# A change to a kernel

A Trainium2 kernel in raw Bass. Each change is traced through the code before it is run; then its result is given, and at the end why.

## The inputs

The reference program's inputs, by name, type and shape:

~~~text
L0_attn_x: float32 [8, 256, 128]
L0_attn_Wqa: float32 [128, 64]
L0_attn_Wqb: float32 [64, 128]
L0_attn_Wkva: float32 [128, 32]
L0_attn_Wkvb: float32 [32, 64]
L0_attn_Wout: float32 [128, 128]
L0_attn_bout: float32 [128]
L0_ffn_wqkv: float32 [2, 128, 1536]
L0_ffn_q_scale: float32 [2, 64]
L0_ffn_k_scale: float32 [2, 64]
L0_ffn_wo: float32 [2, 512, 128]
L0_ffn_ln_g: float32 [2, 128]
L0_ffn_ln_b: float32 [2, 128]
L0_ffn_w1: float32 [2, 128, 682]
L0_ffn_b1: float32 [2, 682]
L0_ffn_w2: float32 [2, 341, 128]
L0_ffn_b2: float32 [2, 128]
~~~

## The kernel

This version passes the check below. Parts that the changes do not touch are left out, as marked.

~~~python
import numpy as np
import concourse.bass as bass
from concourse import mybir
from contextlib import ExitStack
FP32 = mybir.dt.float32
BF16 = mybir.dt.bfloat16
ALU = mybir.AluOpType
ACT = mybir.ActivationFunctionType
AX = mybir.AxisListType
PARTS = 128
BATCH, SEQ, DIM = 8, 256, 128
TILES = SEQ // PARTS
# ... lines 13 to 16 left out
A_QK = A_HEADS + A_KV
A_SCALE = A_D ** -0.5
SPLIT = 3
A_STACK = SPLIT * SPLIT * A_D
DEPTH, HEADS, HD = 2, 8, 64
WINDOW = 64
INNER = HEADS * HD
PAIRS = HEADS // 2
QK_SCALE = 8.0
HID = int(DIM * 4 * 2 / 3)
HCH = [(c, min(PARTS, HID - c)) for c in range(0, HID, PARTS)]
# ... lines 28 to 33 left out
C_ID = 0
C_MA = C_ID + PARTS
# ... lines 36 to 41 left out
def shape_constants():
# ... lines 43 to 49 left out
    q1, k1 = q + PARTS, np.arange(B1K)[None, :] + WINDOW
# ... lines 51 to 64 left out
    scale = base[None, :] ** ((t - f(SEQ // 2)) / f(WINDOW // 2))[:, None]
# ... lines 66 to 71 left out
ONE = 1
class Own:
    def __init__(self, eng, sem, per):
        self.eng, self.sem, self.per, self.n, self.base = eng, sem, per, 0, 0
    def begin(self, index):
        self.base, self.n = index * self.per, 0
    def end(self):
        assert self.n == self.per, (self.sem.name, self.n, self.per)
# ... lines 80 to 83 left out
def build_program(nc, a, out):
    ctx = ExitStack()
    with ctx:
        def sb(name, shape, dt=FP32):
            return ctx.enter_context(nc.sbuf_tensor(name, shape, dt))
# ... lines 89 to 93 left out
        ident = const[:, C_ID:C_MA]
# ... lines 95 to 103 left out
        x_all = sb("x_all", [PARTS, BATCH, TILES, DIM])
        xT = sb("xT", [PARTS, BATCH, SEQ])
# ... lines 106 to 120 left out
        xnT = sb("xnT", [PARTS, SEQ])
# ... lines 122 to 127 left out
        qkT_a = sb("qkT_a", [A_STACK, A_QK, SEQ], BF16)
        p_a = sb("p_a", [PARTS, A_HEADS, PARTS + SEQ])
# ... lines 130 to 133 left out
        pT_a = sb("pT_a", [PARTS, 4, PARTS + SEQ])
        o_a = sb("o_a", [PARTS, TILES, DIM])
        oT_a = sb("oT_a", [PARTS, SEQ])
# ... lines 137 to 142 left out
        wqkv = sb("wqkv", [PARTS, 3 * INNER])
        wo = sb("wo", [PARTS, PAIRS, DIM])
        scales = sb("scales", [PARTS, 2, HD])
        tab_c = sb("tab_c", [PARTS, TILES, 2, HD])
        tab_s = sb("tab_s", [PARTS, TILES, 2, HD])
        hT = sb("hT", [PARTS, SEQ])
# ... lines 149 to 166 stand in the diff
        w2 = sb("w2", [PARTS, NCH, DIM])
        b1 = sb("b1", [PARTS, 2, NCH])
        b2 = sb("b2", [PARTS, 1])
        ln_g = sb("ln_g", [PARTS, 1])
        ln_b = sb("ln_b", [PARTS, 1])
        hTf = sb("hTf", [PARTS, 2, SEQ])
# ... lines 173 to 190 left out
        def S(name):
            if name not in names:
                names[name] = sem(name)
            return names[name]
# ... lines 195 to 200 left out
        USES_A = [(0, 0, 8), (1, 0, 4), (1, 4, 4), (0, 8, 8), (1, 8, 4), (1, 12, 4)]
# ... lines 202 to 207 left out
        def p_slice_a(qt, h):
            return p_a[:, h, 0:PARTS] if qt == 0 else p_a[:, h, PARTS:PARTS + SEQ]
        USES_B = [(0, (0, 2, 4, 6)), (0, (1, 3, 5, 7)), (1, (0, 2)), (1, (1, 3)), (1, (4, 6)), (1, (5, 7))]
        NUB = len(USES_B)
        sc_b = [full(2), full(3), full(4)]
        pj = bank[0]
        pt_b = [full(5), full(6)]
# ... lines 215 to 222 stand in the diff
        @block.sync
        def _(e):
            e.dma_start(const[:, :], a["consts"]).then_inc(ld_c, 16)
            e.dma_start(x_all[:, 0, :, :], a["L0_attn_x"][0].rearrange("(t p) d -> p t d", p=PARTS)).then_inc(ld_x0, 16)
            e.dma_start(wqa[:, :], a["L0_attn_Wqa"]).then_inc(ld_w, 16)
# ... lines 228 to 232 left out
            e.dma_start(x_all[:, 1:BATCH, :, :],
                        a["L0_attn_x"][1:BATCH].rearrange("b (t p) d -> p b t d", p=PARTS)).then_inc(ld_x, 16)
            with e.Fori(0, DEPTH) as l:
                e.wait_ge(S("b_y"), ONE + l * BATCH)
                plain(e)
                one = bass.ds(l, 1)
                e.dma_start(wqkv[:, :], a["L0_ffn_wqkv"][one, :, :].rearrange("o p n -> p (o n)")).then_inc(ld_att, 16)
                e.dma_start(wo[:, :, :], a["L0_ffn_wo"][one, :, :].rearrange("o (c p) n -> p (o c) n", p=PARTS)).then_inc(ld_att, 16)
                e.dma_start(scales[:, 0, :], a["L0_ffn_q_scale"][one, :].broadcast_to([PARTS, HD])).then_inc(ld_att, 16)
                e.dma_start(scales[:, 1, :], a["L0_ffn_k_scale"][one, :].broadcast_to([PARTS, HD])).then_inc(ld_att, 16)
                e.wait_ge(S("f_x"), ONE + l * GROUPS)
                plain(e)
                e.dma_start(w1[:, :], a["L0_ffn_w1"][one, :, :].rearrange("o p n -> p (o n)")).then_inc(ld_ffn, 16)
                w2l = a["L0_ffn_w2"][one, :, :]
                b1l = a["L0_ffn_b1"][one, :]
                for c, (h0, n) in enumerate(HCH):
                    e.dma_start(w2[0:n, c, :], w2l[:, h0:h0 + n, :].rearrange("o p n -> (o p) n")).then_inc(ld_ffn, 16)
                    for half in range(2):
                        col = half * HID + h0
                        e.dma_start(b1[0:n, half, c:c + 1], b1l[:, col:col + n].rearrange("o p -> p o")).then_inc(ld_ffn, 16)
                e.dma_start(b2[:, :], a["L0_ffn_b2"][one, :].rearrange("o p -> p o")).then_inc(ld_ffn, 16)
                e.dma_start(ln_g[:, :], a["L0_ffn_ln_g"][one, :].rearrange("o p -> p o")).then_inc(ld_ffn, 16)
                e.dma_start(ln_b[:, :], a["L0_ffn_ln_b"][one, :].rearrange("o p -> p o")).then_inc(ld_ffn, 16)
            with e.Fori(0, GROUPS) as g:
# ... lines 257 to 262 left out
        def _(t):
            for name in ("a_xnT a_qkv a_st a_sc a_pT a_pv a_oT a_y a_h0T b_qk b_vp b_trT b_sc b_pT b_pv b_y f_h f_ty f_up "
# ... lines 265 to 268 left out
            t.transpose(full(0)[0:A_QL, 0:PARTS], wqa[:, :], ident)
            t.transpose(full(0)[0:A_KVL, PARTS:2 * PARTS], wkva[:, :], ident).then_inc(S("w_t"), 1)
# ... lines 271 to 274 left out
            def a_norm_t(b, first=False):
                t.wait_ge(S("a_xn"), ONE + b + 1)
                if not first:
                    t.wait_ge(S("a_h0T_out"), ONE + b - 1)
                for n in range(TILES):
                    m = t.transpose(misc_a[:, n * PARTS:(n + 1) * PARTS], xn[:, n, :], ident)
# ... lines 281 to 287 left out
            def a_stack_t(b):
                t.wait_ge(S("a_stack"), ONE + b + 1)
                k = 0
                for n in range(TILES):
                    for h0 in range(0, A_QK, 8):
                        hs = min(8, A_QK - h0)
# ... lines 294 to 298 left out
                        dst = pt_a[k % 2].bitcast(BF16)
# ... lines 300 to 304 left out
            def a_scores(b, u):
                qt, h0, nh = USES_A[u]
# ... lines 307 to 310 left out
                dst = sc_a[u % 2]
                per = 512 // keys_a(qt)
                mask = mask_a0 if qt == 0 else mask_a1
                for half in range(2):
                    m = t.matmul(dst[:, half * 512:half * 512 + 512], ident_h[:, :],
                                 mask[:, :, :].rearrange("p a b -> p (a b)") if qt == 0 else
                                 mask[:, :, :, :].rearrange("p a c b -> p (a c b)"), start=True, stop=False,
                                 skip_group_check=True)
                    for i in range(per):
                        h = h0 + half * per + i
                        c = half * 512 + i * keys_a(qt)
                        m = t.matmul(dst[:, c:c + keys_a(qt)], qkT_a[:, h, qt * PARTS:(qt + 1) * PARTS],
                                     qkT_a[:, A_HEADS + h // A_GROUP, 0:keys_a(qt)], start=False, stop=True,
                                     skip_group_check=True)
                m.then_inc(S("a_sc"), 1)
            def a_turn_p(b, h):
# ... lines 327 to 335 left out
                dst = pt_a[h % 2]
# ... lines 337 to 339 left out
            def a_values(b, h):
# ... lines 341 to 346 left out
                for qt in range(TILES):
                    for kb in range(qt + 1):
                        blk = qt + kb
                        m = t.matmul(ov_a[:, qt * DIM + h * A_D:qt * DIM + (h + 1) * A_D],
                                     pT_a[:, h % 4, blk * PARTS:(blk + 1) * PARTS],
                                     v_a[:, kb, kv * A_D:(kv + 1) * A_D], start=(kb == 0), stop=(kb == qt))
                m.then_inc(S("a_pv"), 1)
            def a_out(b, more):
                t.wait_ge(S("a_o"), ONE + b + 1)
                if more:
# ... lines 357 to 359 left out
                for n in range(TILES):
                    m = t.transpose(misc_a[:, n * PARTS:(n + 1) * PARTS], o_a[:, n, :], ident)
# ... lines 362 to 367 left out
            def a_h0(b):
                t.wait_ge(S("a_h0"), ONE + b + 1)
                for n in range(TILES):
                    m = t.transpose(misc_a[:, n * PARTS:(n + 1) * PARTS], z_a[:, n, :], ident)
                m.then_inc(S("a_h0T"), 1)
            def a_body(b, more):
                a_scores(b, 0)
                a_scores(b, 1)
                if more:
# ... lines 377 to 379 left out
                if more:
# ... lines 381 to 394 left out
                if more:
                    a_stack_t(b + 1)
                a_out(b, more)
                a_h0(b)
            t.wait_ge(S("w_ready"), 2)
            a_norm_t(0, first=True)
            a_proj(0)
            a_stack_t(0)
            with t.Fori(0, BATCH - 1) as b:
                a_body(b, True)
            a_body(BATCH - 1, False)
            def b_proj(i, n):
                if n == 0:
                    t.wait_ge(S("b_hT"), ONE + 2 * i + 2)
                    t.wait_ge(S("b_trT_out"), ONE + 4 * i)
                else:
                    t.wait_ge(S("b_rot"), ONE + 2 * i + 1)
                for c in range(2):
                    m = t.matmul(pj[:, c * INNER:(c + 1) * INNER], hT[:, n * PARTS:(n + 1) * PARTS],
                                 wqkv[:, c * INNER:(c + 1) * INNER], start=True, stop=True)
                m.then_inc(S("b_qk"), 1)
            def b_v(i):
                t.wait_ge(S("b_rot"), ONE + 2 * i + 2)
                for n in range(TILES):
# ... lines 419 to 462 stand in the diff
                    t.wait_ge(S("b_x"), ONE + i)
                if p == 2:
                    t.wait_ge(S("b_o"), ONE + 2 * i + 1)
                for kb in range(2):
                    q0 = kb * PARTS
                    for k in range(2):
# ... lines 469 to 475 stand in the diff
                t.wait_ge(S("b_o"), ONE + 2 * i + 2)
# ... lines 477 to 502 stand in the diff
                for n in range(GT):
                    m = t.transpose(lnf[0][:, n * PARTS:(n + 1) * PARTS], hTf[:, n // TILES, (n % TILES) * PARTS:(n % TILES + 1) * PARTS], ident)
                m.then_inc(S("f_h"), 1)
            def f_back_t(i):
                t.wait_ge(S("f_y"), ONE + i + 1)
                t.wait_ge(S("f_yT"), ONE + i)
                for n in range(GT):
                    m = t.transpose(lnf[1][:, n * PARTS:(n + 1) * PARTS], yf[:, n, :], ident)
                m.then_inc(S("f_ty"), 1)
            def f_up(i, c):
                if c == 0:
                    t.wait_ge(S("f_yT"), ONE + i + 1)
                h0, n = HCH[c]
# ... lines 516 to 520 left out
                for half in range(2):
                    col = (1 - half) * HID + h0
                    m = t.matmul(up[half][c % 2][0:n, :], w1[:, col:col + n], yfT[:, :], start=True, stop=True)
                    m.then_inc(S("f_up"), 1)
            def f_down(i, c):
                h0, n = HCH[c]
# ... lines 527 to 532 left out
            def f_body(i, more):
                f_up(i, 0)
                f_up(i, 1)
                if more:
# ... lines 537 to 541 left out
                if more:
                    f_back_t(i + 1)
            with t.Fori(0, DEPTH) as l:
                i0 = l * BATCH
                t.wait_ge(ld_att, l * 64 + 64)
                t.wait_ge(S("a_h0T_out"), ONE + BATCH)
                t.wait_ge(S("f_x"), ONE + l * GROUPS)
# ... lines 549 to 558 stand in the diff
                f_norm_t(g0)
                f_back_t(g0)
                with t.Fori(0, GROUPS - 1) as g:
                    f_body(g0 + g, True)
                f_body(g0 + (GROUPS - 1), False)
            t.wait_ge(S("f_x"), ONE + DEPTH * GROUPS)
            for g in range(GROUPS):
                for n in range(GT):
                    m = t.transpose(full(g)[:, n * PARTS:(n + 1) * PARTS],
                                    xT[:, 2 * g + n // TILES, (n % TILES) * PARTS:(n % TILES + 1) * PARTS], ident)
                m.then_inc(S("last_t"), 1)
        @block.scalar
        def _(s):
            for name in ("a_xnT_out a_st_out a_exp a_pT_act a_oT_out a_h0T_out b_hT b_sq b_v b_trT_out b_exp b_pT_act b_o "
# ... lines 573 to 575 left out
            s.activation(wqaT[:, :], full(0)[0:A_QL, 0:PARTS], ACT.Copy).then_inc(S("w_copied"), 1)
            s.activation(wkvaT[:, :], full(0)[0:A_KVL, PARTS:2 * PARTS], ACT.Copy).then_inc(S("w_copied"), 1)
            s.wait_ge(S("w_prod"), 1)
            s.activation(w_a[:, 0:DIM], full(1)[:, 0:DIM], ACT.Copy).then_inc(S("w_ready"), 1)
            s.activation(w_a[:, DIM:A_W].rearrange("p (c x) -> p c x", c=2),
                         full(1)[:, DIM:A_W].rearrange("p (x c) -> p c x", c=2), ACT.Copy).then_inc(S("w_ready"), 1)
            def a_xnT(b):
                s.wait_ge(S("a_xnT"), ONE + b + 1)
                s.wait_ge(S("a_qkv"), ONE + b)
                s.activation(xnT[:, :], misc_a[:, 0:SEQ], ACT.Copy).then_inc(S("a_xnT_out"), 1)
            def a_stack_out(b):
                k = 0
                for n in range(TILES):
                    for h0 in range(0, A_QK, 8):
                        hs = min(8, A_QK - h0)
# ... lines 591 to 593 left out
                        src = pt_a[k % 2].bitcast(BF16)[0:A_STACK, 0:hs * PARTS].rearrange("p (h q) -> p h q", h=hs)
                        s.activation(qkT_a[:, h0:h0 + hs, n * PARTS:(n + 1) * PARTS], src, ACT.Copy)\
                            .then_inc(S("a_st_out"), 1)
                        k += 1
            def a_exp(b, u):
                qt, h0, nh = USES_A[u]
# ... lines 600 to 603 left out
                nk = keys_a(qt)
                for i in range(nh):
                    m = s.activation(p_slice_a(qt, h0 + i), sc_a[u % 2][:, i * nk:(i + 1) * nk], ACT.Exp,
                                     bias=nm_a[:, qt, h0 + i:h0 + i + 1], scale=A_SCALE,
                                     accum_out=sum_a[:, qt, h0 + i:h0 + i + 1])
                m.then_inc(S("a_exp"), 1)
            def a_pT_out(b, h):
# ... lines 611 to 613 left out
                s.activation(pT_a[:, h % 4, :], pt_a[h % 2][:, 0:PARTS + SEQ], ACT.Copy).then_inc(S("a_pT_act"), 1)
            def a_tail(b):
                s.wait_ge(S("a_oT"), ONE + b + 1)
                s.activation(oT_a[:, :], misc_a[:, 0:SEQ], ACT.Copy).then_inc(S("a_oT_out"), 1)
                s.wait_ge(S("a_h0T"), ONE + b + 1)
                s.activation(xT[:, bass.ds(b, 1), :].rearrange("p o s -> p (o s)"), misc_a[:, 0:SEQ], ACT.Copy)\
                    .then_inc(S("a_h0T_out"), 1)
            def a_body(b, more):
                a_exp(b, 0)
                a_exp(b, 1)
                if more:
# ... lines 625 to 635 left out
                if more:
# ... lines 637 to 640 left out
            with s.Fori(0, BATCH - 1) as b:
                a_body(b, True)
            a_body(BATCH - 1, False)
            def b_hT(i, b):
                s.wait_ge(S("b_vp"), ONE + 2 * i)
                src = xT[:, bass.ds(b, 1), :].rearrange("p o s -> p (o s)")
                s.activation(hT[0:64, :], src[0:64, :], ACT.Copy).then_inc(S("b_hT"), 1)
                s.activation(hT[64:128, 1:SEQ], src[64:128, 0:SEQ - 1], ACT.Copy).then_inc(S("b_hT"), 1)
            def b_sq(i, n):
# ... lines 650 to 679 stand in the diff
                if h >= 4:
                    s.wait_ge(S("b_pv"), ONE + i * PAIRS + h // 2 - 1)
                s.activation(pT_b[:, h % 4, :], pt_b[h % 2][:, 0:PARTS + SEQ], ACT.Copy).then_inc(S("b_pT_act"), 1)
            def b_o(i, k):
                s.wait_ge(S("b_pv"), ONE + i * PAIRS + 2 * k + 2)
# ... lines 685 to 712 stand in the diff
                for n in range(2):
                    s.activation(hTf[0:64, n, :], src[0:64, n, :], ACT.Copy).then_inc(S("f_hT"), 1)
                    s.activation(hTf[64:128, n, 1:SEQ], src[64:128, n, 0:SEQ - 1], ACT.Copy).then_inc(S("f_hT"), 1)
            def f_yT(i):
                s.wait_ge(S("f_ty"), ONE + i + 1)
                s.wait_ge(S("f_up"), ONE + i * (2 * NCH))
                s.activation(yfT[:, :], lnf[1], ACT.Identity, bias=ln_b[:, 0:1], scale=ln_g[:, 0:1])\
                    .then_inc(S("f_yT"), 1)
            def f_gate(i, c):
                h0, n = HCH[c]
                s.wait_ge(S("f_up"), ONE + i * (2 * NCH) + 2 * c + 1)
                s.wait_ge(S("f_act"), ONE + i * NCH)
                s.activation(gate[0:n, c, :], up[0][c % 2][0:n, :], ACT.Gelu, bias=b1[0:n, 1, c:c + 1])\
                    .then_inc(S("f_gate"), 1)
            def f_body(i, g, more):
                if more:
# ... lines 729 to 731 left out
                if more:
                    f_yT(i + 1)
            with s.Fori(0, DEPTH) as l:
                i0 = l * BATCH
                s.wait_ge(S("b_zero"), 2)
                s.wait_ge(S("f_x"), ONE + l * GROUPS)
                s.wait_ge(S("a_h0T_out"), ONE + BATCH)
# ... lines 739 to 749 stand in the diff
                f_hT(g0, 0)
                f_yT(g0)
                with s.Fori(0, GROUPS - 1) as g:
                    f_body(g0 + g, g, True)
                f_body(g0 + (GROUPS - 1), GROUPS - 1, False)
        @block.vector
        def _(v):
            for name in ("a_ve a_xn a_rope a_nm a_pT_dve a_o a_ve2 a_h0 b_tab b_ss b_n2 b_rot b_r8 b_scq b_mx b_nm b_inv "
                         "b_p b_pT_dve b_x f_st f_mv f_ve f_y f_act f_x").split():
# ... lines 759 to 765 stand in the diff
            v.tensor_copy(ident_h[:, :], ident)
            v.tensor_copy(mask_a0[:, :, :], const[:, C_MA:C_MB0].unsqueeze(1).broadcast_to([PARTS, 4, PARTS]))
            v.tensor_copy(mask_a1[:, :, 1, :], const[:, C_MA:C_MB0].unsqueeze(1).broadcast_to([PARTS, 2, PARTS]))
            v.tensor_copy(mask_b0[:, :, :], const[:, C_MB0:C_MB1].unsqueeze(1).broadcast_to([PARTS, 4, PARTS]))
# ... lines 770 to 776 left out
            def a_stats(b, x_loaded):
# ... lines 778 to 780 left out
                src = x_all[:, bass.ds(b, 1), :, :].rearrange("p o t d -> p (o t) d")
                for n in range(TILES):
                    m = v.bn_stats(st[:, n, :], src[:, n, :])
# ... lines 784 to 789 left out
            def a_norm(b):
                src = x_all[:, bass.ds(b, 1), :, :].rearrange("p o t d -> p (o t) d")
                v.wait_ge(S("a_rs"), ONE + b + 1)
                v.wait_ge(S("a_xnT"), ONE + b)
                for n in range(TILES):
                    m = v.tensor_scalar(xn[:, n, :], src[:, n, :], mv[:, n, 0:1], rs1[:, n:n + 1],
                                        ALU.subtract, ALU.mult)
                m.then_inc(S("a_xn"), 1)
            def a_rope(b):
# ... lines 799 to 804 left out
                v.tensor_tensor(rope_c[:, :, :, :], qk, bcast_heads(cos_a, TILES, A_QK, A_D), ALU.mult)
                for k in range(2):
                    v.tensor_tensor(rope_s[:, :, :, k::2], qk[:, :, :, 1 - k::2],
                                    bcast_heads(sin_a[:, :, k::2], TILES, A_QK, A_D // 2), ALU.mult)
                v.tensor_copy(v_new[:, :, :], qkv[:, :, w:A_W]).then_inc(S("a_rope"), 1)
            def a_max(b, u):
                qt, h0, nh = USES_A[u]
# ... lines 812 to 814 left out
                nk = keys_a(qt)
                own_s.step(v.tensor_reduce(mx_a[:, qt, h0:h0 + nh], sc_a[u % 2][:, :].rearrange("p (h k) -> p h k", k=nk),
                                           AX.X, ALU.max))
                v.tensor_scalar(nm_a[:, qt, h0:h0 + nh], mx_a[:, qt, h0:h0 + nh], -A_SCALE, None, ALU.mult)\
                    .then_inc(S("a_nm"), 1)
            def a_pT_out(b, h):
# ... lines 821 to 823 left out
                v.tensor_copy(pT_a[:, h % 4, :], pt_a[h % 2][:, 0:PARTS + SEQ]).then_inc(S("a_pT_dve"), 1)
            def a_o(b):
                v.wait_ge(S("a_exp"), ONE + b * NUA + NUA)
                own_s.step(v.reciprocal(inv_a[:, :, :], sum_a[:, :, :]))
# ... lines 828 to 833 left out
            def a_tail(b):
# ... lines 835 to 838 left out
                for k in range(2):
                    src = y_a if k == 0 else z_a
# ... lines 841 to 858 left out
                    else:
                        for n in range(TILES):
                            m = v.tensor_scalar(z_a[:, n, :], z_a[:, n, :], mv2[:, n, 0:1], rs2[:, n:n + 1],
                                                ALU.subtract, ALU.mult)
                        m.then_inc(S("a_h0"), 1)
                own_t.end()
            def a_body(b, more):
                own_s.begin(b)
                a_max(b, 0)
                if more:
                    a_stats(b + 1, ld_x)
                a_max(b, 1)
                if more:
# ... lines 872 to 874 left out
                if more:
# ... lines 876 to 890 left out
            with v.Fori(0, BATCH - 1) as b:
                a_body(b, True)
            a_body(BATCH - 1, False)
            def l_tables(l):
                v.wait_ge(ld_att, l * 64 + 64)
                v.wait_ge(S("b_rot"), ONE + l * (BATCH * TILES))
                for n in range(TILES):
                    v.tensor_tensor(tab_c[:, n, :, :], rot_raw[:, 0, n, :, :], scales[:, :, :], ALU.mult)
                    for k in range(2):
                        o = slice(k * (HD // 2), (k + 1) * (HD // 2))
                        p = slice((1 - k) * (HD // 2), (2 - k) * (HD // 2))
                        m = v.tensor_tensor(tab_s[:, n, :, o], rot_raw[:, 1, n, :, o], scales[:, :, p], ALU.mult)
                m.then_inc(S("b_tab"), 1)
                v.wait_ge(S("b_tab"), ONE + l + 1)
            def b_norms(i, n):
                v.wait_ge(S("b_sq"), ONE + 2 * i + n + 1)
                v.wait_ge(S("b_r"), ONE + 2 * i)
                v.tensor_reduce(ss[:, n, :], sq[:, :, :].rearrange("p c (h d) -> p (c h) d", d=HD), AX.X, ALU.add)\
                    .then_inc(S("b_ss"), 1)
                v.wait_ge(S("b_ss"), ONE + 2 * i + n + 1)
                v.tensor_scalar(ss[:, n, :], ss[:, n, :], TINY, None, ALU.max).then_inc(S("b_n2"), 1)
            def b_rot(i, n):
                v.wait_ge(S("b_trT"), ONE + 4 * i)
                v.wait_ge(S("b_qkr"), ONE + 2 * i)
                src = pj[:, :].rearrange("p (c h d) -> p c h d", c=2, d=HD)
                v.tensor_tensor(rc[:, n, :, :].rearrange("p c (h d) -> p c h d", d=HD), src,
                                tab_c[:, n, :, :].unsqueeze(2).broadcast_to([PARTS, 2, HEADS, HD]), ALU.mult)
                dst = rs[:, n, :, :].rearrange("p c (h d) -> p c h d", d=HD)
                for k in range(2):
                    o = slice(k * (HD // 2), (k + 1) * (HD // 2))
                    p = slice((1 - k) * (HD // 2), (2 - k) * (HD // 2))
# ... lines 922 to 954 stand in the diff
                    v.wait_ge(S("b_pv"), ONE + i * PAIRS + h // 2 - 1)
                v.tensor_copy(pT_b[:, h % 4, :], pt_b[h % 2][:, 0:PARTS + SEQ]).then_inc(S("b_pT_dve"), 1)
            def b_x(i, b):
# ... lines 958 to 986 stand in the diff
                    m = v.bn_stats(stf[:, n, :], lnf[0][:, n * PARTS:(n + 1) * PARTS])
                m.then_inc(S("f_st"), 1)
                v.wait_ge(S("f_st"), ONE + i + 1)
                plain(v)
# ... lines 991 to 995 left out
            def f_norm(i):
                v.wait_ge(S("f_rs"), ONE + i + 1)
                v.wait_ge(S("f_ty"), ONE + i)
                for n in range(GT):
                    m = v.tensor_scalar(yf[:, n, :], lnf[0][:, n * PARTS:(n + 1) * PARTS], mvf[:, n, 0:1],
                                        rsf[:, n:n + 1], ALU.subtract, ALU.mult)
                m.then_inc(S("f_y"), 1)
            def f_act(i, c):
                h0, n = HCH[c]
# ... lines 1005 to 1007 left out
                v.scalar_tensor_tensor(out=act[0:n, c, :], in0=up[1][c % 2][0:n, :], scalar=b1[0:n, 0, c:c + 1],
                                       in1=gate[0:n, c, :], op0=ALU.add, op1=ALU.mult).then_inc(S("f_act"), 1)
# ... lines 1010 to 1014 left out
            def f_body(i, g, more):
                f_act(i, 0)
                f_act(i, 1)
                if more:
                    f_stats(i + 1)
                f_act(i, 2)
                if more:
                    f_norm(i + 1)
                f_x(i, g)
# ... lines 1024 to 1036 stand in the diff
                f_norm(g0)
                with v.Fori(0, GROUPS - 1) as g:
                    f_body(g0 + g, g, True)
                f_body(g0 + (GROUPS - 1), GROUPS - 1, False)
            for g in range(GROUPS):
# ... lines 1042 to 1054 left out
            for g in range(GROUPS):
                for n in range(GT):
                    m = v.tensor_scalar(xl[:, g, n, :], full(g)[:, n * PARTS:(n + 1) * PARTS], mvl[:, g, n, 0:1],
                                        rsl[:, g * GT + n:g * GT + n + 1], ALU.subtract, ALU.mult)
# ... lines 1059 to 1064 left out
        def _(g):
            for name in ("a_rs a_sum a_stack a_v a_rs2 b_r b_add b_qkr f_rs").split():
# ... lines 1067 to 1071 left out
            def a_split(b):
# ... lines 1073 to 1079 left out
                for i in range(SPLIT):
                    for n in range(TILES):
                        for h0, h1, dst in ((0, A_HEADS, stack[:, n, 0:A_HEADS, i, :, :]),
                                            (A_HEADS, A_QK, stack[:, n, A_HEADS:A_QK, :, i, :])):
                            m = g.tensor_copy(dst, rest[:, n, h0:h1, :].unsqueeze(2)
                                              .broadcast_to([PARTS, h1 - h0, SPLIT, A_D]))
# ... lines 1086 to 1114 left out
            def b_norm(i, n):
                g.wait_ge(S("b_n2"), ONE + 2 * i + n + 1)
                g.wait_ge(S("b_r8"), ONE + i)
                g.tensor_tensor(r_qk[:, n, :], ss[:, n, :], minus_half[:, :], ALU.pow).then_inc(S("b_r"), 1)
                g.wait_ge(S("b_rot"), ONE + 2 * i + n + 1)
                g.tensor_tensor(rc[:, n, :, :], rc[:, n, :, :], rs[:, n, :, :], ALU.add).then_inc(S("b_add"), 1)
                g.wait_ge(S("b_add"), ONE + 2 * i + n + 1)
                k = rc[:, n, 1, :].rearrange("p (h d) -> p h d", d=HD)
                g.tensor_tensor(k, k, r_qk[:, n, HEADS:2 * HEADS].unsqueeze(2).broadcast_to([PARTS, HEADS, HD]),
                                ALU.mult).then_inc(S("b_qkr"), 1)
# ... lines 1125 to 1155 left out
~~~

## The check

Each version is built for the chip and then run in the instruction-level simulator with its race detector on. The run must end, and the outputs must be finite and agree with the reference within bounds. A version can fail by a data race, a semaphore race, a deadlock, NaN or inf, wrong values, a read of memory that it has not written, or a refusal by the build. The simulator fills memory that was never written with NaN and refuses most reads of bytes that still belong to an earlier tile.

## Change 1, to the kernel above

~~~diff
--- before.py
+++ after.py
@@ -149,18 +149,17 @@
         sq = sb("sq", [PARTS, 2, INNER])
         ss = sb("ss", [PARTS, TILES, 2 * HEADS])
         r_qk = sb("r_qk", [PARTS, TILES, 2 * HEADS])
-        r_q8 = sb("r_q8", [PARTS, TILES, HEADS])
+        r_q8 = [sb(f"r_q8{i}", [PARTS, TILES, HEADS]) for i in range(2)]
         rc = sb("rc", [PARTS, TILES, 2, INNER])
         rs = sb("rs", [PARTS, TILES, 2, INNER])
-        qkT = sb("qkT", [PARTS, 2, PAIRS, SEQ])
-        v_b = sb("v_b", [PARTS, TILES, INNER])
-        p_b0 = sb("p_b0", [PARTS, HEADS, PARTS])
-        p_b1 = sb("p_b1", [PARTS, HEADS, SEQ])
-        mx_b = sb("mx_b", [PARTS, TILES, HEADS])
-        nm_b = sb("nm_b", [PARTS, TILES, HEADS])
-        scq_b = sb("scq_b", [PARTS, TILES, HEADS])
-        sum_b = sb("sum_b", [PARTS, TILES, HEADS])
-        inv_b = sb("inv_b", [PARTS, TILES, HEADS])
+        qkT = [sb(f"qkT{i}", [PARTS, 2, PAIRS, SEQ]) for i in range(2)]
+        v_b = [sb(f"v_b{i}", [PARTS, TILES, INNER]) for i in range(2)]
+        p_b0 = [sb(f"p_b0{i}", [PARTS, HEADS, PARTS]) for i in range(2)]
+        p_b1 = [sb(f"p_b1{i}", [PARTS, HEADS, SEQ]) for i in range(2)]
+        mx_b = [sb(f"mx_b{i}", [PARTS, TILES, HEADS]) for i in range(2)]
+        nm_b = [sb(f"nm_b{i}", [PARTS, TILES, HEADS]) for i in range(2)]
+        sum_b = [sb(f"sum_b{i}", [PARTS, TILES, HEADS]) for i in range(2)]
+        inv_b = [sb(f"inv_b{i}", [PARTS, TILES, HEADS]) for i in range(2)]
         pT_b = sb("pT_b", [PARTS, 4, PARTS + SEQ])
         oT_b = sb("oT_b", [PARTS, PAIRS, SEQ])
         w1 = sb("w1", [PARTS, 2 * HID])
@@ -215,8 +214,10 @@
         ov_b = full(7)
         def keys_b(qt):
             return PARTS if qt == 0 else B1K
-        def p_slice_b(qt, h):
-            return p_b0[:, h, :] if qt == 0 else p_b1[:, h, WINDOW:SEQ]
+        def p_slice_b(par, qt, h):
+            return p_b0[par][:, h, :] if qt == 0 else p_b1[par][:, h, WINDOW:SEQ]
+        def done(x, per, first):
+            return per * x if first else per * (x - 1)
         lnf = [full(0), full(1)]
         up = [[full(2), full(3)], [full(4), full(5)]]
         down = full(6)
@@ -419,44 +420,45 @@
                     m = t.matmul(pj[:, n * INNER:(n + 1) * INNER], hT[:, n * PARTS:(n + 1) * PARTS],
                                  wqkv[:, 2 * INNER:3 * INNER], start=True, stop=True)
                     m.then_inc(S("b_vp"), 1)
-            def b_turn_qk(i):
-                for n in range(TILES):
-                    t.wait_ge(S("b_qkr"), ONE + 2 * i + n + 1)
-                    for c in range(2):
-                        if n == 0:
-                            t.wait_ge(S("b_v"), ONE + 2 * i + c + 1)
-                        else:
-                            t.wait_ge(S("b_trT_out"), ONE + 4 * i + c + 1)
-                        for p in range(PAIRS):
-                            m = t.transpose(pj[:, c * 512 + p * PARTS:c * 512 + (p + 1) * PARTS],
-                                            rc[:, n, c, p * PARTS:(p + 1) * PARTS], ident)
-                        m.then_inc(S("b_trT"), 1)
-            def b_scores(i, u):
+            def b_turn_qk(i, n):
+                t.wait_ge(S("b_qkr"), ONE + 2 * i + n + 1)
+                for c in range(2):
+                    if n == 0:
+                        t.wait_ge(S("b_v"), ONE + 2 * i + c + 1)
+                    else:
+                        t.wait_ge(S("b_trT_out"), ONE + 4 * i + c + 1)
+                    for p in range(PAIRS):
+                        m = t.transpose(pj[:, c * 512 + p * PARTS:c * 512 + (p + 1) * PARTS],
+                                        rc[:, n, c, p * PARTS:(p + 1) * PARTS], ident)
+                    m.then_inc(S("b_trT"), 1)
+            def b_scores(x, par, u):
                 qt, heads = USES_B[u]
                 nk = keys_b(qt)
                 if u == 0:
-                    t.wait_ge(S("b_trT_out"), ONE + 4 * i + 4)
-                t.wait_ge(S("b_exp"), ONE + i * NUB + u - 2) if u >= 2 else t.wait_ge(S("b_exp"), ONE + i * NUB)
+                    t.wait_ge(S("b_trT_out"), ONE + 4 * x + 4)
+                t.wait_ge(S("b_exp"), ONE + x * NUB + (u - 2 if u >= 2 else 0))
                 dst = sc_b[u % 3]
                 mask = mask_b0[:, :, :] if qt == 0 else mask_b1[:, :, :]
+                k0, k1 = (0, PARTS) if qt == 0 else (WINDOW, SEQ)
                 t.matmul(dst[:, 0:len(heads) * nk], ident_h[:, :], mask.rearrange("p a b -> p (a b)"),
                          start=True, stop=False, skip_group_check=True)
                 for n, h in enumerate(heads):
                     r = (h % 2) * HD
-                    m = t.matmul(dst[:, n * nk:(n + 1) * nk], qkT[r:r + HD, 0, h // 2, qt * PARTS:(qt + 1) * PARTS],
-                                 qkT[r:r + HD, 1, h // 2, SEQ * 0 + (0 if qt == 0 else WINDOW):(PARTS if qt == 0 else SEQ)],
-                                 start=False, stop=True, skip_group_check=True)
+                    m = t.matmul(dst[:, n * nk:(n + 1) * nk],
+                                 qkT[par][r:r + HD, 0, h // 2, qt * PARTS:(qt + 1) * PARTS],
+                                 qkT[par][r:r + HD, 1, h // 2, k0:k1], start=False, stop=True,
+                                 skip_group_check=True)
                 m.then_inc(S("b_sc"), 1)
-            def b_turn_p(i, h):
+            def b_turn_p(i, par, h):
                 t.wait_ge(S("b_p"), ONE + i * HEADS + h + 1)
-                name = "b_pT_act" if h % 2 == 0 else "b_pT_dve"
-                t.wait_ge(S(name), ONE + i * (HEADS // 2) + h // 2)
+                t.wait_ge(S("b_pT_act" if h % 2 == 0 else "b_pT_dve"), ONE + i * (HEADS // 2) + h // 2)
                 dst = pt_b[h % 2]
-                t.transpose(dst[:, 0:PARTS], p_b0[:, h, :], ident)
+                t.transpose(dst[:, 0:PARTS], p_b0[par][:, h, :], ident)
                 for kb in range(2):
-                    m = t.transpose(dst[:, (kb + 1) * PARTS:(kb + 2) * PARTS], p_b1[:, h, kb * PARTS:(kb + 1) * PARTS], ident)
+                    m = t.transpose(dst[:, (kb + 1) * PARTS:(kb + 2) * PARTS],
+                                    p_b1[par][:, h, kb * PARTS:(kb + 1) * PARTS], ident)
                 m.then_inc(S("b_pT"), 1)
-            def b_values(i, p):
+            def b_values(i, par, p):
                 t.wait_ge(S("b_pT_act"), ONE + i * (HEADS // 2) + p + 1)
                 t.wait_ge(S("b_pT_dve"), ONE + i * (HEADS // 2) + p + 1)
                 if p == 0:
@@ -469,7 +471,7 @@
                         h = 2 * p + k
                         src = pT_b[:, h % 4, 0:SEQ] if kb == 0 else pT_b[:, h % 4, SEQ:SEQ + PARTS]
                         m = t.matmul(ov_b[k * HD:(k + 1) * HD, (p % 2) * SEQ + q0:(p % 2) * SEQ + SEQ],
-                                     v_b[:, kb, h * HD:(h + 1) * HD], src, start=(kb == 0), stop=(kb == 1),
+                                     v_b[par][:, kb, h * HD:(h + 1) * HD], src, start=(kb == 0), stop=(kb == 1),
                                      skip_group_check=True)
                 m.then_inc(S("b_pv"), 1)
             def b_out(i):
@@ -477,26 +479,43 @@
                 for p in range(PAIRS):
                     m = t.matmul(ov_b[:, 0:SEQ], wo[:, p, :], oT_b[:, p, :], start=(p == 0), stop=(p == PAIRS - 1))
                 m.then_inc(S("b_y"), 1)
-            def b_body(i, more):
-                b_scores(i, 0)
-                b_scores(i, 1)
-                b_scores(i, 2)
-                if more:
-                    b_proj(i + 1, 0)
-                b_scores(i, 3)
-                b_scores(i, 4)
-                if more:
-                    b_proj(i + 1, 1)
-                b_scores(i, 5)
-                for h in range(HEADS):
-                    b_turn_p(i, h)
-                    if h % 2 == 0 and h:
-                        b_values(i, h // 2 - 1)
-                b_values(i, PAIRS - 1)
-                if more:
+            def b_step(i, par, one, two):
+                nxt = 1 - par
+                if one:
                     b_v(i + 1)
-                    b_turn_qk(i + 1)
+                b_turn_p(i, par, 0)
+                b_turn_p(i, par, 1)
+                if one:
+                    b_turn_qk(i + 1, 0)
+                b_values(i, par, 0)
+                b_turn_p(i, par, 2)
+                b_turn_p(i, par, 3)
+                if one:
+                    b_turn_qk(i + 1, 1)
+                b_values(i, par, 1)
+                if one:
+                    b_scores(i + 1, nxt, 0)
+                if two:
+                    b_proj(i + 2, 0)
+                if one:
+                    b_scores(i + 1, nxt, 1)
+                b_turn_p(i, par, 4)
+                b_turn_p(i, par, 5)
+                if one:
+                    b_scores(i + 1, nxt, 2)
+                b_values(i, par, 2)
+                b_turn_p(i, par, 6)
+                b_turn_p(i, par, 7)
+                if one:
+                    b_scores(i + 1, nxt, 3)
+                b_values(i, par, 3)
+                if two:
+                    b_proj(i + 2, 1)
+                if one:
+                    b_scores(i + 1, nxt, 4)
                 b_out(i)
+                if one:
+                    b_scores(i + 1, nxt, 5)
             def f_norm_t(i):
                 t.wait_ge(S("f_hT"), ONE + 4 * i + 4)
                 t.wait_ge(S("f_y"), ONE + i)
@@ -549,10 +568,17 @@
                 b_proj(i0, 0)
                 b_proj(i0, 1)
                 b_v(i0)
-                b_turn_qk(i0)
-                with t.Fori(0, BATCH - 1) as b:
-                    b_body(i0 + b, True)
-                b_body(i0 + (BATCH - 1), False)
+                b_turn_qk(i0, 0)
+                b_turn_qk(i0, 1)
+                b_proj(i0 + 1, 0)
+                b_proj(i0 + 1, 1)
+                for u in range(NUB):
+                    b_scores(i0, 0, u)
+                with t.Fori(0, (BATCH - 2) // 2) as j:
+                    b_step(i0 + 2 * j, 0, True, True)
+                    b_step(i0 + 2 * j + 1, 1, True, True)
+                b_step(i0 + (BATCH - 2), 0, True, False)
+                b_step(i0 + (BATCH - 1), 1, False, False)
                 g0 = l * GROUPS
                 t.wait_ge(ld_ffn, (l + 1) * (16 * FFN_LOADS))
                 t.wait_ge(S("b_x"), ONE + i0 + BATCH)
@@ -650,30 +676,31 @@
                 s.wait_ge(S("b_qk"), ONE + 2 * i + n + 1)
                 s.wait_ge(S("b_ss"), ONE + 2 * i + n)
                 s.activation(sq[:, :, :].rearrange("p c n -> p (c n)"), pj[:, :], ACT.Square).then_inc(S("b_sq"), 1)
-            def b_v(i):
+            def b_v(x, par, first=False):
                 for n in range(TILES):
-                    s.wait_ge(S("b_vp"), ONE + 2 * i + n + 1)
-                    s.wait_ge(S("b_pv"), ONE + i * PAIRS)
-                    s.activation(v_b[:, n, :], pj[:, n * INNER:(n + 1) * INNER], ACT.Copy).then_inc(S("b_v"), 1)
-            def b_qkT(i):
-                for n in range(TILES):
-                    for c in range(2):
-                        s.wait_ge(S("b_trT"), ONE + 4 * i + 2 * n + c + 1)
-                        s.wait_ge(S("b_sc"), ONE + i * NUB)
-                        s.activation(qkT[:, c, :, n * PARTS:(n + 1) * PARTS],
-                                     pj[:, c * 512:(c + 1) * 512].rearrange("p (a q) -> p a q", a=PAIRS),
-                                     ACT.Copy).then_inc(S("b_trT_out"), 1)
-            def b_exp(i, u):
+                    s.wait_ge(S("b_vp"), ONE + 2 * x + n + 1)
+                    if n == 0:
+                        s.wait_ge(S("b_pv"), ONE + done(x, PAIRS, first))
+                    s.activation(v_b[par][:, n, :], pj[:, n * INNER:(n + 1) * INNER], ACT.Copy).then_inc(S("b_v"), 1)
+            def b_qkT(x, par, n, first=False):
+                for c in range(2):
+                    s.wait_ge(S("b_trT"), ONE + 4 * x + 2 * n + c + 1)
+                    if n == 0 and c == 0:
+                        s.wait_ge(S("b_sc"), ONE + done(x, NUB, first))
+                    s.activation(qkT[par][:, c, :, n * PARTS:(n + 1) * PARTS],
+                                 pj[:, c * 512:(c + 1) * 512].rearrange("p (a q) -> p a q", a=PAIRS),
+                                 ACT.Copy).then_inc(S("b_trT_out"), 1)
+            def b_exp(x, par, u, first=False):
                 qt, heads = USES_B[u]
-                s.wait_ge(S("b_sc"), ONE + i * NUB + u + 1)
-                s.wait_ge(S("b_nm"), ONE + i * NUB + u + 1)
+                s.wait_ge(S("b_sc"), ONE + x * NUB + u + 1)
+                s.wait_ge(S("b_nm"), ONE + x * NUB + u + 1)
                 if u == 0:
-                    s.wait_ge(S("b_pT"), ONE + i * HEADS)
+                    s.wait_ge(S("b_pT"), ONE + done(x, HEADS, first))
                 nk = keys_b(qt)
                 for n, h in enumerate(heads):
-                    m = s.activation(p_slice_b(qt, h), sc_b[u % 3][:, n * nk:(n + 1) * nk], ACT.Exp,
-                                     bias=nm_b[:, qt, h:h + 1], scale=scq_b[:, qt, h:h + 1],
-                                     accum_out=sum_b[:, qt, h:h + 1])
+                    m = s.activation(p_slice_b(par, qt, h), sc_b[u % 3][:, n * nk:(n + 1) * nk], ACT.Exp,
+                                     bias=nm_b[par][:, qt, h:h + 1], scale=r_q8[par][:, qt, h:h + 1],
+                                     accum_out=sum_b[par][:, qt, h:h + 1])
                 m.then_inc(S("b_exp"), 1)
             def b_pT_out(i, h):
                 s.wait_ge(S("b_pT"), ONE + i * HEADS + h + 1)
@@ -685,28 +712,36 @@
                 s.wait_ge(S("b_y"), ONE + i)
                 s.activation(oT_b[:, 2 * k:2 * k + 2, :], ov_b[:, :].rearrange("p (a q) -> p a q", a=2), ACT.Copy)\
                     .then_inc(S("b_o"), 1)
-            def b_body(i, b, more):
-                if more:
-                    b_hT(i + 1, b + 1)
-                b_exp(i, 0)
-                b_exp(i, 1)
-                b_exp(i, 2)
-                if more:
-                    b_sq(i + 1, 0)
-                b_exp(i, 3)
-                b_exp(i, 4)
-                if more:
-                    b_sq(i + 1, 1)
-                b_exp(i, 5)
+            def b_step(i, b, par, one, two):
+                nxt = 1 - par
+                if one:
+                    b_v(i + 1, nxt)
                 b_pT_out(i, 0)
+                if one:
+                    b_qkT(i + 1, nxt, 0)
                 b_pT_out(i, 2)
+                if one:
+                    b_qkT(i + 1, nxt, 1)
+                if two:
+                    b_hT(i + 2, b + 2)
+                if one:
+                    b_exp(i + 1, nxt, 0)
+                if two:
+                    b_sq(i + 2, 0)
                 b_pT_out(i, 4)
                 b_o(i, 0)
+                if one:
+                    b_exp(i + 1, nxt, 1)
                 b_pT_out(i, 6)
+                if one:
+                    b_exp(i + 1, nxt, 2)
+                    b_exp(i + 1, nxt, 3)
                 b_o(i, 1)
-                if more:
-                    b_v(i + 1)
-                    b_qkT(i + 1)
+                if two:
+                    b_sq(i + 2, 1)
+                if one:
+                    b_exp(i + 1, nxt, 4)
+                    b_exp(i + 1, nxt, 5)
             def f_hT(i, g):
                 s.wait_ge(S("f_h"), ONE + i)
                 src = xT[:, bass.ds(g * 2, 2), :]
@@ -739,11 +774,19 @@
                 b_hT(i0, 0)
                 b_sq(i0, 0)
                 b_sq(i0, 1)
-                b_v(i0)
-                b_qkT(i0)
-                with s.Fori(0, BATCH - 1) as b:
-                    b_body(i0 + b, b, True)
-                b_body(i0 + (BATCH - 1), BATCH - 1, False)
+                b_v(i0, 0, first=True)
+                b_qkT(i0, 0, 0, first=True)
+                b_qkT(i0, 0, 1, first=True)
+                b_hT(i0 + 1, 1)
+                b_sq(i0 + 1, 0)
+                b_sq(i0 + 1, 1)
+                for u in range(NUB):
+                    b_exp(i0, 0, u, first=True)
+                with s.Fori(0, (BATCH - 2) // 2) as j:
+                    b_step(i0 + 2 * j, 2 * j, 0, True, True)
+                    b_step(i0 + 2 * j + 1, 2 * j + 1, 1, True, True)
+                b_step(i0 + (BATCH - 2), BATCH - 2, 0, True, False)
+                b_step(i0 + (BATCH - 1), BATCH - 1, 1, False, False)
                 g0 = l * GROUPS
                 s.wait_ge(ld_ffn, (l + 1) * (16 * FFN_LOADS))
                 s.wait_ge(S("b_x"), ONE + i0 + BATCH)
@@ -759,7 +802,9 @@
                 v.sem_inc(S(name), ONE)
             v.memset(minus_half[:, :], -0.5).then_inc(S("half"), 1)
             v.memset(hT[64:128, 0:1], 0.0).then_inc(S("b_zero"), 1)
-            v.memset(p_b1[:, :, 0:WINDOW], 0.0).then_inc(S("b_zero"), 1)
+            for par in range(2):
+                m = v.memset(p_b1[par][:, :, 0:WINDOW], 0.0)
+            m.then_inc(S("b_zero"), 1)
             v.memset(hTf[64:128, :, 0:1], 0.0).then_inc(S("f_zero"), 1)
             v.memset(mask_a1[:, :, 0, :], 0.0)
             v.wait_ge(ld_c, 16)
@@ -922,33 +967,32 @@
                     m = v.tensor_tensor(dst[:, :, :, o], src[:, :, :, p],
                                         tab_s[:, n, :, o].unsqueeze(2).broadcast_to([PARTS, 2, HEADS, HD // 2]), ALU.mult)
                 m.then_inc(S("b_rot"), 1)
-            def b_r8(i):
-                v.wait_ge(S("b_r"), ONE + 2 * i + 2)
-                v.tensor_scalar(r_q8[:, :, :], r_qk[:, :, 0:HEADS], QK_SCALE, None, ALU.mult).then_inc(S("b_r8"), 1)
-            def b_scq(i):
-                v.wait_ge(S("b_r8"), ONE + i + 1)
-                v.wait_ge(S("b_exp"), ONE + i * NUB)
-                v.tensor_copy(scq_b[:, :, :], r_q8[:, :, :]).then_inc(S("b_scq"), 1)
-                v.wait_ge(S("b_scq"), ONE + i + 1)
-            def b_max(i, u):
+            def b_r8(x, par, first=False):
+                v.wait_ge(S("b_r"), ONE + 2 * x + 2)
+                v.wait_ge(S("b_exp"), ONE + done(x, NUB, first))
+                v.tensor_scalar(r_q8[par][:, :, :], r_qk[:, :, 0:HEADS], QK_SCALE, None, ALU.mult)\
+                    .then_inc(S("b_r8"), 1)
+            def b_max(x, par, u):
                 qt, heads = USES_B[u]
                 nk = keys_b(qt)
-                v.wait_ge(S("b_sc"), ONE + i * NUB + u + 1)
+                v.wait_ge(S("b_sc"), ONE + x * NUB + u + 1)
                 hs = slice(heads[0], heads[-1] + 1, 2)
-                v.tensor_reduce(mx_b[:, qt, hs], sc_b[u % 3][:, 0:len(heads) * nk].rearrange("p (h k) -> p h k", k=nk),
+                v.tensor_reduce(mx_b[par][:, qt, hs],
+                                sc_b[u % 3][:, 0:len(heads) * nk].rearrange("p (h k) -> p h k", k=nk),
                                 AX.X, ALU.max).then_inc(S("b_mx"), 1)
-                v.wait_ge(S("b_mx"), ONE + i * NUB + u + 1)
-                v.scalar_tensor_tensor(out=nm_b[:, qt, hs], in0=mx_b[:, qt, hs], scalar=-1.0, in1=scq_b[:, qt, hs],
-                                       op0=ALU.mult, op1=ALU.mult).then_inc(S("b_nm"), 1)
-            def b_probs(i, heads, k):
+                v.wait_ge(S("b_mx"), ONE + x * NUB + u + 1)
+                v.scalar_tensor_tensor(out=nm_b[par][:, qt, hs], in0=mx_b[par][:, qt, hs], scalar=-1.0,
+                                       in1=r_q8[par][:, qt, hs], op0=ALU.mult, op1=ALU.mult).then_inc(S("b_nm"), 1)
+            def b_probs(i, par, k):
                 v.wait_ge(S("b_exp"), ONE + i * NUB + (4 if k == 0 else 6))
-                h0 = heads[0]
-                v.reciprocal(inv_b[:, :, h0:h0 + 4], sum_b[:, :, h0:h0 + 4]).then_inc(S("b_inv"), 1)
+                h0 = 4 * k
+                v.reciprocal(inv_b[par][:, :, h0:h0 + 4], sum_b[par][:, :, h0:h0 + 4]).then_inc(S("b_inv"), 1)
                 v.wait_ge(S("b_inv"), ONE + 2 * i + k + 1)
-                for h in heads:
-                    v.tensor_scalar(p_slice_b(0, h), p_slice_b(0, h), inv_b[:, 0, h:h + 1], None, ALU.mult)
-                    v.tensor_scalar(p_slice_b(1, h), p_slice_b(1, h), inv_b[:, 1, h:h + 1], None, ALU.mult)\
-                        .then_inc(S("b_p"), 1)
+                for h in range(h0, h0 + 4):
+                    for qt in range(2):
+                        m = v.tensor_scalar(p_slice_b(par, qt, h), p_slice_b(par, qt, h),
+                                            inv_b[par][:, qt, h:h + 1], None, ALU.mult)
+                    m.then_inc(S("b_p"), 1)
             def b_pT_out(i, h):
                 v.wait_ge(S("b_pT"), ONE + i * HEADS + h + 1)
                 if h >= 4:
@@ -958,29 +1002,33 @@
                 v.wait_ge(S("b_y"), ONE + i + 1)
                 x = xT[:, bass.ds(b, 1), :].rearrange("p o s -> p (o s)")
                 v.tensor_tensor(x, ov_b[:, 0:SEQ], x, ALU.add).then_inc(S("b_x"), 1)
-            def b_body(i, b, more):
-                b_scq(i)
-                b_max(i, 0)
-                b_max(i, 1)
-                b_max(i, 2)
-                b_max(i, 3)
-                if more:
-                    b_norms(i + 1, 0)
-                    b_rot(i + 1, 0)
-                b_max(i, 4)
-                b_max(i, 5)
-                b_probs(i, (0, 1, 2, 3), 0)
-                if more:
-                    b_norms(i + 1, 1)
-                    b_rot(i + 1, 1)
+            def b_step(i, b, par, one, two):
+                nxt = 1 - par
+                b_probs(i, par, 0)
                 b_pT_out(i, 1)
-                b_probs(i, (4, 5, 6, 7), 1)
+                b_probs(i, par, 1)
                 b_pT_out(i, 3)
+                if one:
+                    b_max(i + 1, nxt, 0)
+                if two:
+                    b_norms(i + 2, 0)
+                    b_rot(i + 2, 0)
                 b_pT_out(i, 5)
+                if one:
+                    b_max(i + 1, nxt, 1)
+                    b_max(i + 1, nxt, 2)
                 b_pT_out(i, 7)
-                if more:
-                    b_r8(i + 1)
+                if one:
+                    b_max(i + 1, nxt, 3)
+                if two:
+                    b_norms(i + 2, 1)
+                    b_rot(i + 2, 1)
+                if one:
+                    b_max(i + 1, nxt, 4)
+                    b_max(i + 1, nxt, 5)
                 b_x(i, b)
+                if two:
+                    b_r8(i + 2, par)
             def f_stats(i):
                 v.wait_ge(S("f_h"), ONE + i + 1)
                 for n in range(GT):
@@ -1024,13 +1072,18 @@
             with v.Fori(0, DEPTH) as l:
                 i0 = l * BATCH
                 l_tables(l)
-                for n in range(TILES):
-                    b_norms(i0, n)
-                    b_rot(i0, n)
-                b_r8(i0)
-                with v.Fori(0, BATCH - 1) as b:
-                    b_body(i0 + b, b, True)
-                b_body(i0 + (BATCH - 1), BATCH - 1, False)
+                for x, par in ((i0, 0), (i0 + 1, 1)):
+                    for n in range(TILES):
+                        b_norms(x, n)
+                        b_rot(x, n)
+                    b_r8(x, par, first=(par == 0))
+                for u in range(NUB):
+                    b_max(i0, 0, u)
+                with v.Fori(0, (BATCH - 2) // 2) as j:
+                    b_step(i0 + 2 * j, 2 * j, 0, True, True)
+                    b_step(i0 + 2 * j + 1, 2 * j + 1, 1, True, True)
+                b_step(i0 + (BATCH - 2), BATCH - 2, 0, True, False)
+                b_step(i0 + (BATCH - 1), BATCH - 1, 1, False, False)
                 g0 = l * GROUPS
                 v.wait_ge(ld_ffn, (l + 1) * (16 * FFN_LOADS))
                 f_stats(g0)
~~~

### Trace

1. Hunks in order.
   - Allocations: `r_q8`, `qkT`, `v_b`, `p_b0`, `p_b1`, `mx_b`, `nm_b`, `sum_b` and `inv_b` become pairs. `scq_b` goes.
   - Helpers: `p_slice_b(par, ...)` and `done(x, per, first)`.
   - Tensor: `b_turn_qk` takes n. Scores, turns and values take a parity. `b_body` becomes `b_step`, and the prologue runs two items ahead.
   - Scalar: `b_v`, `b_qkT` and `b_exp` use pairs and `done` thresholds. `scale` reads `r_q8[par]`. New step order.
   - Vector: two memsets with one increment, `b_scq` removed, `b_r8` gains a wait on `b_exp`, new step order and prologue.

2. Names and operands. The formatted names give `p_b00`, `p_b01`, `p_b10`, `p_b11`, `r_q80`, `r_q81`, all distinct. The new operands are SBUF fp32 slices of the former shapes, and the [P,1] scale is the same kind as the `scq_b` one. `per * x` and `2 * j` resemble the printed `2 * i`. `x - 1` resembles `ONE + b - 1`.

3. Space. Growth per partition: `qkT` 8192, `v_b` 4096, `p_b0` 4096, `p_b1` 8192, small tiles under 300 bytes, so about 24.3 KiB. The Trainium skill gives about 208 KiB usable per partition. Printed tiles such as `p_a`, `x_all`, `xT`, `rc`, `rs` and `wqkv` add much, and many sizes stand in left-out lines, so the total cannot be formed. A rough count with guessed sizes falls near but under the limit. This remains a risk, not a finding.

4. Item coverage. BATCH = 8, so j = 0, 1, 2 gives steps 0 to 5 with `two`. Step 6 has only `one`, and step 7 has neither. Step 5 prepares item 7, and step 6 scores item 7. Item 0 is scored in the prologue. Every item gets 2 `b_qk`, 2 `b_vp`, 4 `b_trT`, 6 `b_sc`, 8 `b_pT`, 4 `b_pv` and 1 `b_y`. i0 is 0 or 8, both even, so the parity carries over between layers.

5. `done` thresholds. Does `per * (x - 1)` cover the last user of the pair's half, item x-2? For x = 3, `b_exp` waits for `b_pT` 16, which is items 0 and 1, and item 1 has parity 1. For x = 9 in layer 1, 8*8 = 64 covers item 7. With `first` and x = 8, 64 covers item 6 and more. `b_qkT` (6 per item) and `b_v` (4 per item) follow the same arithmetic. Waiting only at n == 0 suffices, as the threshold does not depend on n.

6. The removed block. `b_scq` contained `v.wait_ge(S("b_r8"), ...)`. Now `b_max` reads `r_q8[par]` on Vector, which `b_r8` wrote on Vector, with no direct wait. The skill warns that the DRAIN does not make such a read safe, and that a semaphore or an intervening DVE op removes the fault. What lies between?
   - For item i0, `b_norms(i0 + 1, 0)` issues a reduce and waits on `b_ss`.
   - For item i0+1, `b_max(i0, 0..5)` intervenes, each with `v.wait_ge(S("b_mx"), ...)`.
   - For item i+2, written at the end of step i, step i+1 runs `b_probs`, whose `b_inv` wait is met by a later Vector instruction.
   
   Vector is strict FIFO by the skill, and the printed code signals whole groups through the last `m`. The value has therefore landed. Scalar's read of the scale is behind `b_nm`, which is later still.

7. Overwriting `r_q8[par]`. `b_r8(x)` waits for `b_exp` 6(x-1). For x = 2 that is 6, all exps of item 0. The `nm_b` computations of item 0 precede those exps. `r_qk` is rewritten by `b_norm(x)` on GpSimd behind `b_r8` >= x, so `b_r8(x-1)` has read it.

8. `nm_b` and `mx_b` have no `done` wait. `b_max(x, par, u)` waits for `b_sc`. `b_scores(x, ..)` waits for `b_exp` >= 6x, which covers item x-2's exps. `sum_b` and `inv_b` of item x-2 are read before `b_p`, hence before the `b_pT` that `b_exp(x, u=0)` awaits.

9. Score banks. Slot u%3 was last used by u-3, and exp count x*6+u-2 includes it. u = 0, 1 and 2 wait for all of item x-1. Exp waits for `b_nm`, so Vector and Scalar do not read one bank together.

10. Projection banks. `b_proj(i+2, 0)` awaits `b_trT_out` 4(i+2), the whole of item i+1. `b_proj(.., 1)` awaits `b_rot`, which follows `b_sq` through `b_norms`. `b_v` awaits both rotations. Each `b_turn_qk` half awaits the matching `b_v` or `b_trT_out`. `rc` is rewritten only after `b_trT` 4x and `b_qkr` 2x.

11. Prologue for deadlock. Tensor does item 0's projection, v and turns, then projects item 1. Scalar does `b_qkT(i0)` before `b_hT(i0 + 1, 1)`, whose need, `b_vp` 2, is met. Vector does items 0 and 1 before any `b_max`, and Tensor issues both projections before scores. GpSimd's `b_norm(1)` needs `b_r8` 1, posted by `b_r8(i0)`. Scores 3 needs exp 0, which needs max 0 and Vector reaches that. No cycle.

12. Step i = 0, first half.
    - Tensor `b_v(1)` needs `b_rot` 4, already there. Turn 0 needs `b_p` 1 from `b_probs(0, 0, 0)`.
    - Turn_qk(1,0) needs Scalar `b_v(1)`, first in its step.
    - Values 0 needs Scalar out 0 and Vector out 1.
    - Turn_qk(1,1) needs `b_trT_out` 5 from `b_qkT(1, 1, 0)`, which comes before Scalar out 2.
    - Values 1 needs outs 2 and 3. Scores(1,0) then needs `b_trT_out` 8.
    - Proj(2,0) needs `b_hT` 6, which awaits only `b_vp` 4.

13. Step i = 0, second half.
    - Vector max(1,0), Scalar exp(1,0), then sq(2,0), then Vector norms and rot(2,0), then out 5. Tensor has already issued proj(2,0).
    - Values 2 needs out 4, out 5 and `b_o` 1. Scalar does out 4 and `b_o(0,0)` after sq(2,0).
    - Scalar exp(1,1) needs max 1, after out 5. Out 6 needs turn 6, and turn 6 needs `b_pT_act` 3, from out 4.
    - Scores 3 needs exp 0. Values 3 needs out 6 and out 7; Vector's max 2 before out 7 needs scores 2, earlier on Tensor.
    - Exps 2 and 3 need maxes 2 and 3, then `b_o(0,1)`, sq(2,1), norms and rot(2,1), max 4.
    - Scores 4 needs exp 1; `b_out` needs `b_o` 2; scores 5 needs exp 2. `b_r8(2)` needs `b_r` 6 from GpSimd, whose own need is `b_r8` 2, posted in the prologue.
    
    The order is acyclic. Step 3 repeats it with parity 1. Steps 6 and 7 only drop terms.

14. GpSimd's calling loop is left out. One `b_norm` per item and n in order fits these waits, and nothing printed changes it.

15. Memory first use. `p_b1` columns 0:64 are zeroed for both parities, and the increment on the last memset keeps the total at 2. `pT_b` slots reused by h = 0 to 3 are behind `b_pT`, raised by a turn issued after the previous item's values; MATMULs complete in program order by the skill. `xT` of item b+2 is read after `f_x` or `a_h0T_out`, while `b_x` writes item b.

16. Weighing. No fault was found in order, counts or slots. The riskiest new access is the `r_q8[par]` read in `b_max`, closed by the `b_ss`, `b_mx` or `b_inv` wait between. The remaining doubt is the unformed SBUF total. The forecast is a pass.

Verdict before the run: it passes the check (chance of passing: 76 in 100).

### Result

The version passed the check.

## Why change 1 passed

A near version deadlocked:

~~~text
DeadlockException: Deadlock detected!
simulate(): machine quiescent with 16 timeline(s) still parked — deadlock:
  Core 0: ACT waits for DVE, DVE waits for ACT.
  The program has branches, so an instruction said to be still to come may never run.
  Core 0: ACT is stuck at I-4116 (FusedRegOps, just before kernel.py:701): b_nm (Sem169) is 1 and must be >= 2. DVE I-3161 (TensorScalarPtr, kernel.py:984) would add 1, but comes 3 instructions after I-3155, where DVE is stuck; 23 more instructions would add to it.
[cut]
~~~

From that version to this one:

~~~diff
--- before.py
+++ after.py
@@ -1077,5 +1077,5 @@
                         b_norms(x, n)
                         b_rot(x, n)
-                    b_r8(x, par, first=True)
+                    b_r8(x, par, first=(par == 0))
                 for u in range(NUB):
                     b_max(i0, 0, u)
~~~

The place that could break most easily is the Vector prologue, where `b_r8(x, par, first=(par == 0))` runs for i0 and i0 + 1 before any `b_max(i0, 0, u)`. Inside it stands `v.wait_ge(S("b_exp"), ONE + done(x, NUB, first))`. With `first` false, `done` gives 6 * (x - 1): 0 for x = 1 and 48 for x = 9. Those are the exps of all items before i0, so none of item i0 is demanded. Its own half of `r_q8` was last read by item x - 2, which that count covers.

The near version passed `first=True` for both. Then x = 1 demands 6 exps, all of item 0. Scalar's exp 0 waits for `b_nm`, which only `b_max` on Vector raises above its opening `ONE`, after that wait. The message fits: ACT is stuck with `b_nm` at 1, needing 2, and the DVE instruction that would add 1 comes 3 instructions after I-3155, where DVE is stuck. The wait at I-3155 is cut from the message; likely it is this one on `b_exp`. The rule comes from the code: an engine must not wait for a count whose increments depend on its own later instructions.

The later steps call `b_r8(i + 2, par)` with `first` false: 6 * (i + 1) exps, items up to i, already requested by that step.

The trace in hindsight. The forecast was right. Step 11 decided it, but it let the Vector prologue through without evaluating the new `b_exp` wait of `b_r8(i0 + 1, 1)`, whose value is 0 in layer 0 and 48 in layer 1. Step 5 had the formula and step 7 tried it only at x = 2, where it gives 6. Step 16 ranked the `r_q8[par]` read riskiest, not this threshold. 

Step 2 argued by resemblance to printed expressions, step 3 guessed the unseen tile sizes, and step 14 rested on the left-out GpSimd loop. The result settles all three for the build and the simulator: the expressions were accepted, the tiles fit, and the loop matches the waits. Behaviour on a chip was not run.

To carry over. When double buffering moves a second item's preparation ahead of the first item's work, evaluate each new reuse wait in the prologue with its actual flag and index, and check that the demanded increments do not depend on later instructions of the waiting engine.
